# A change to a kernel

A Trainium2 kernel in Tile. Each change is traced through the code before it is run; then its result is given, and at the end why.

## The inputs

The reference program's inputs, by name, type and shape:

~~~text
L0_attn_x: float32 [8, 512, 256]
L0_attn_w_gate: float32 [256, 4]
L0_attn_w_q: float32 [256, 128]
L0_attn_w_k: float32 [4, 256, 128]
L0_attn_w_v: float32 [4, 256, 256]
L0_attn_w_gk1: float32 [4, 256, 16]
L0_attn_w_gk2: float32 [4, 16, 128]
L0_attn_b_gk: float32 [4, 128]
L0_attn_w_ks: float32 [256, 128]
L0_attn_w_vs: float32 [256, 256]
L0_attn_w_gk1s: float32 [256, 16]
L0_attn_w_gk2s: float32 [16, 128]
L0_attn_b_gks: float32 [128]
L0_attn_w_g: float32 [256, 256]
L0_attn_w_o: float32 [256, 256]
L0_attn_norm_w: float32 [64]
L0_ffn_Ws: float32 [256, 8]
L0_ffn_bs: float32 [8]
L0_ffn_W1: float32 [8, 256, 1024]
L0_ffn_b1: float32 [8, 1024]
L0_ffn_W2: float32 [8, 1024, 256]
L0_ffn_b2: float32 [8, 256]
~~~

## The kernel

This version passes the check below. Parts that the changes do not touch are left out, as marked.

~~~python
from contextlib import ExitStack
import concourse.bass as bass
import concourse.tile as tile
from concourse import mybir
from concourse._compat import with_exitstack
F32 = mybir.dt.float32
I32 = mybir.dt.int32
BF16 = mybir.dt.bfloat16
AF = mybir.ActivationFunctionType
ALU = mybir.AluOpType
AX = mybir.AxisListType
P = 128
B, S, D = 8, 512, 256
# ... lines 14 to 18 left out
DK, DV = H * HK, H * HV
# ... lines 20 to 144 left out
):
# ... lines 146 to 153 left out
        psum["acc"] = way_ctx.enter_context(tc.tile_pool(name=f"acc{way}", bufs=2, space=PSUM))
# ... lines 155 to 159 left out
        return psum["acc"].tile([P, 512], F32, tag="acc", name=name)
# ... lines 161 to 406 left out
    def attention_by_chunks():
        with ExitStack() as actx:
            wc = actx.enter_context(tc.tile_pool(name="wc", bufs=1))
# ... lines 410 to 416 left out
            at = wc.tile([P, NCH // 2, H, CH], F32, name="at")
            vbuf = [wc.tile([P, NC, 2, DV], F32, name=f"vals{i}") for i in range(2)]
            wms = [wc.tile([P, HV, NCH], F32, name=f"wm{i}") for i in range(NG)]
            zero = vbuf[0][CH : CH + 1, 0, 0, :]
            def zeros(t):
                for i in range(2):
                    nc.gpsimd.memset(t[(1 - i) * CH : (2 - i) * CH, :, i, :], 0.0)
# ... lines 424 to 448 left out
            def low_rank_memories():
                tp = bank("w1t_m")
                for k in range(2):
                    nc.tensor.transpose(
                        tp[: ML, k * P : (k + 1) * P], wgk1[:, k, :M, :].rearrange("p m r -> p (m r)"), ident
                    )
                w1t = up.tile([ML, 2 * P], F32, tag="w1t", name="w1t_m")
                nc.scalar.copy(w1t, tp[: ML, : 2 * P])
                for k in range(2):
                    fp_ = bank(f"wgkp_m{k}")
                    nc.tensor.matmul(
                        fp_,
                        lhsT=w1t[:, k * P : (k + 1) * P],
                        rhs=wgk2m.rearrange("p m f -> p (m f)"),
                        start=True,
                        stop=True,
                    )
                    nc.scalar.copy(wgk[:, k, :M, :], fp_.rearrange("p (m f) -> p m f", m=M))
# ... lines 467 to 481 left out
            def a_moments(b):
                state[b]["of_a"] = moments(sp, state[b]["x"], f"a{b}")
            def a_rows(b):
                q = state[b]
                q["xn"] = bp.tile([P, NC, D], F32, tag="xn", name=f"xn_{b}")
                normalised(q["x"], q["xn"], *q["of_a"])
                q["xrows"] = dpool.tile([1 + S, D], F32, name=f"xrows_{b}")
                nc.sync.dma_start(out=q["xrows"][0:1, :], in_=zero)
                nc.sync.dma_start(out=q["xrows"][1:, :].rearrange("(c p) d -> p c d", p=P), in_=q["xn"])
                q["yrows"] = dpool.tile([1 + M * CAP, DV], F32, name=f"yrows_{b}")
                nc.sync.dma_start(out=q["yrows"][0:1, :], in_=zero)
            def a_turned(b, pair=True):
                q = state[b]
                q["xT"] = bp.tile([P, 2, S], F32, tag="xT", bufs=4, name=f"xnT_{b}")
                turned(q["xT"], q["xn"], f"a{b}", pair)
# ... lines 497 to 526 left out
            def chosen(b):
                q = state[b]
                lg_in = q["gate"][:, :, DV:]
                mx = sp.tile([P, NC], F32, tag="mx", name=f"mx_{b}")
                nc.vector.tensor_reduce(mx, lg_in, AX.X, ALU.max)
                lg = sp.tile([P, NC, M], F32, tag="lg", name=f"lg_{b}")
                nc.vector.tensor_tensor(lg, lg_in, mx.unsqueeze(2).to_broadcast([P, NC, M]), ALU.subtract)
                nc.vector.tensor_scalar(lg, lg, LN_TINY, None, ALU.max)
                q["ex"] = sp.tile([P, NC, M], F32, tag="ex", name=f"ex_{b}")
                nc.scalar.activation(q["ex"], lg, AF.Exp)
                other = lg.unsqueeze(2).to_broadcast([P, NC, M, M])
                own = lg.unsqueeze(3).to_broadcast([P, NC, M, M])
                ahead = sp.tile([P, NC, M, M], F32, tag="ahead", bufs=1, name=f"ahead_{b}")
                tie = sp.tile([P, NC, M, M], F32, tag="tie", bufs=1, name=f"tie_{b}")
                nc.vector.tensor_tensor(ahead, other, own, ALU.is_gt)
                nc.vector.tensor_tensor(tie, other, own, ALU.is_equal)
                lower = C("lower").unsqueeze(1).to_broadcast([P, NC, M * M])
                nc.vector.tensor_tensor(
                    tie.rearrange("p c m j -> p c (m j)"), tie.rearrange("p c m j -> p c (m j)"), lower, ALU.mult
                )
                nc.vector.tensor_tensor(ahead, ahead, tie, ALU.add)
                sel = q["sel"] = sp.tile([P, NC, M], F32, tag="sel", name=f"sel_{b}")
                nc.vector.tensor_reduce(sel, ahead, AX.X, ALU.add)
                nc.vector.tensor_scalar(sel, sel, 1.5, None, ALU.is_lt)
                later = q["later"] = sp.tile([P, NC, M], F32, tag="later", name=f"later_{b}")
                nc.vector.memset(later[:, NC - 1, :], 0.0)
                for c in range(NC - 2, -1, -1):
                    nc.vector.tensor_tensor(later[:, c, :], later[:, c + 1, :], sel[:, c + 1, :], ALU.add)
# ... lines 555 to 636 left out
            def kept_tokens(b, *pairs):
                q = state[b]
                for n in pairs:
                    if n % 2 == 0:
                        q["xc", n // 2] = bp.tile([P, NC, D], F32, tag="xc", name=f"xc_{b}_{n // 2}")
                    src = bp.tile([P, 2], I32, tag="src", bufs=4, name=f"src_{b}_{n}")
                    nc.vector.tensor_copy(src, q["src_f"][:, 2 * n : 2 * n + 2])
                    for i in range(2):
                        gathered(q["xc", n // 2][:, 2 * (n % 2) + i, :], q["xrows"], src[:, i : i + 1])
# ... lines 646 to 828 left out
            class Group:
# ... lines 830 to 849 left out
                def tokens(self):
                    u = self.u
                    if self.gi == 0:
                        return
                    self.xT = bp.tile([P, 2, S], F32, tag="xT", bufs=4, name=f"xcT_{u}")
                    turned(self.xT, state[self.b]["xc", self.gi - 1], f"c{u}", False)
                def gates(self):
                    u = self.u
                    if self.gi == 0:
                        self.xT = state[self.b]["xT"]
                    zp = self.projected(lambda k, m: wgk[:, k, m, :], "zp", False)
                    self.az = az = up.tile([P, S], F32, tag="az", bufs=1, name=f"az_{u}")
                    self.rz = rz = up.tile([P, S], F32, tag="rz", bufs=1, name=f"rz_{u}")
                    for m, ts in self.mems:
                        nc.scalar.activation(az[:, ts], zp[:, ts], AF.Abs, bias=bgk[:, m : m + 1])
                        nc.scalar.activation(rz[:, ts], zp[:, ts], AF.Relu, bias=nbgk[:, m : m + 1], scale=-1.0)
                def logs(self):
                    nc.scalar.activation(self.az, self.az, AF.Exp, scale=-1.0)
                    nc.scalar.activation(self.az, self.az, AF.Ln, bias=1.0)
                def values(self):
                    self.vals = vbuf[self.i % 2]
                    for i in range(NC // 2):
                        vp = acc_bank(f"vp_{self.u}_{i}")
                        for j in range(2):
                            n = 2 * i + j
                            m = self.mems[n * len(self.mems) // NC][0]
                            for k in range(2):
                                nc.tensor.matmul(
                                    vp[:, j * DV : (j + 1) * DV],
                                    lhsT=self.xT[:, k, n * P : (n + 1) * P],
                                    rhs=wv[:, k, m, :],
                                    start=(k == 0),
                                    stop=(k == 1),
                                )
                        for j in range(2):
                            js = slice(j * CH, (j + 1) * CH)
                            nc.scalar.copy(
                                self.vals[js, 2 * i : 2 * i + 2, j, :], vp[js, :].rearrange("p (c f) -> p c f", c=2)
                            )
# ... lines 889 to 979 left out
                                lhsT=kn[:, p * P + h * HK : p * P + (h + 1) * HK],
                                rhs=vals[:, p, :, h * HV : (h + 1) * HV],
                                start=True,
                                stop=True,
                            )
                    us = up.tile([P, HV, NCH], F32, tag="us", bufs=1, name=f"us_{u}")
                    nc.vector.tensor_tensor_scan(
                        us.rearrange("p v c -> p (v c)"),
                        kv,
                        self.wm.rearrange("p v c -> p (v c)"),
                        0.0,
                        ALU.add,
                        ALU.mult,
                    )
                    self.st = up.tile([P, NCH, 2, HV], F32, tag="st", bufs=1, name=f"st_{u}")
                    for i in range(2):
                        nc.scalar.activation(
                            self.st[:, :, i, :], us.rearrange("p v c -> p c v"), AF.Copy, scale=C("odd")[:, i : i + 1]
                        )
                def carried(self):
                    u, b, gi = self.u, self.b, self.gi
                    if self.sums:
                        for g in range(2):
                            nc.tensor.matmul(
                                self.op[g],
                                lhsT=ident,
                                rhs=state[b]["ysum"][:, :, g * P : (g + 1) * P],
                                start=False,
                                stop=False,
                                skip_group_check=True,
                            )
                    for c in (c for run in self.runs for c in run[1:]):
                        for g in range(2):
                            hs = slice(g * P // 2, (g + 1) * P // 2)
                            nc.tensor.matmul(
                                self.op[g][self.half(g, c), c // 2, :],
                                lhsT=self.qa[hs, c * CH : (c + 1) * CH],
                                rhs=self.st[hs, c - 1].rearrange("p i v -> p (i v)"),
                                start=False,
                                stop=True,
                                skip_group_check=True,
                            )
                    if self.sums:
                        state[b]["op"] = self.op
                        return
                    og = bp.tile([P, NC, DV], F32, tag="o_s" if gi == 0 else "o_m", name=f"o_{u}")
                    nc.scalar.copy(og[:, :, :P], self.op[0])
                    for i in range(2):
                        nc.vector.tensor_copy(og[i * CH : (i + 1) * CH, :, P:], self.op[1][self.half(1, i)])
                    if gi == 0:
                        state[b]["o"] = og
                        return
                    nc.sync.dma_start(
                        out=state[b]["yrows"][1 + (gi - 1) * S : 1 + gi * S, :].rearrange("(n p) f -> p n f", p=P), in_=og
                    )
            def weight_square(n):
                w = wq if n == 2 * NS else (wk, wv)[n % 2][:, :, n // 2, :]
                size = 2 * (DV if n % 2 and n < 2 * NS else DK)
                sq = up.tile([P, 2 * DV], F32, tag="og", name=f"wsq_{n}")
                sqv = sq[:, :size].rearrange("p (k f) -> p k f", k=2)
                nc.scalar.activation(sqv, w, AF.Square, accum_out=squares[:, n : n + 1])
            kinds = [(b, gi) for b in range(B - 2) for gi in range(NG)]
            kinds += [(b, gi) for b in (B - 2, B - 1) for gi in (1, 2)] + [(B - 2, 0), (B - 1, 0)]
            groups = [Group(i, *kind) for i, kind in enumerate(kinds)]
            n_groups = len(groups)
            slots = {}
            def put(i, slot, rank, fn, *args):
                slots.setdefault((i, slot), []).append((rank, fn, args))
            def run(i, slot):
                for _, fn, args in sorted(slots.pop((i, slot), []), key=lambda w: w[0]):
                    fn(*args)
            def at_group(b, gi):
                return kinds.index((b, gi))
            for g in groups[2:]:
                put(g.i - 2, "B", 0, g.tokens)
            for n in range(2 * NS + 1):
                put(n + 1, "X", 9, weight_square, n)
            for b in range(1, B):
                i = at_group(b, 1) - 1
                if b > 1:
# ... lines 1060 to 1066 stand in the diff
                put(i - 2, "V", 0, placed, b)
                put(i - 2, "D", 0, who_product, b)
                put(i - 2, "S", 0, own_rows, b)
                put(i - 2, "Y", 0, spread_product, b)
                put(i - 2, "W", 1, kept_rows, b)
                put(i - 2, "W", 1, kept_tokens, b, 0)
                put(i - 2, "W", 6, kept_tokens, b, 1)
                put(i - 1, "V", 3, kept_tokens, b, 2)
                put(i - 1, "W", 0, kept_tokens, b, 3)
                put(i - 2, "W", 5, output_places, b)
                for n in range(2):
                    put(NG * b - 2, "X", 2, silu_log, b, n)
                    put(NG * b - 2, "W", 7, silu_sum, b, n)
                    put(NG * b - 1, "X", 2, silu_exp, b, n)
                    put(NG * b - 1, "W", 1, silu, b, n)
            for b in range(B):
                i = at_group(b, 2)
                put(i, "W", 8, outputs_of, b, 0)
                put(i + 1, "V", 3, outputs_of, b, 1)
                put(i + 1, "X", 0, outputs_of, b, 2)
                put(i + 1, "Y", 1, outputs_of, b, 3)
                if b < B - 2:
                    put(i + 1, "W", 4, combined, b)
                    put(i + 2, "V", 1, o_norms, b)
                    put(i + 2, "W", 2, o_gated, b)
                    put(i + 3, "A", 1, o_turned, b)
                    put(i + 3, "B", 2, o_projected, b)
                    put(i + 3, "X" if b == B - 4 else "W", 2, residual, b)
                    put(i + 3, "W", 3, f_moments, b)
                    put(i + 4, "W", 0, f_rows, b)
                    put(i + 5, "A", 0, f_turned, b)
                    put(i + 5, "B", 2, f_logits, b)
                    put(i + 5, "W", 0, f_exps, b)
                    put(i + 5, "W", 3, f_shares, b)
            b, i = B - 2, at_group(B - 2, 0)
            put(i - 1, "W", 5, y_sums, b, 0, 1)
            put(i, "V", 0, y_sums, b, 2, 3)
            put(i, "W", 1, squares_and_gates, b)
            put(i + 1, "B", 0, o_norms, b)
            put(i + 1, "B", 1, y_sums, B - 1, 0, 1)
            put(i + 1, "S", 0, y_sums, B - 1, 2, 3)
            put(i + 1, "S", 1, o_scaled, b)
            def in_turn(g):
                i = g.i
                n = groups[i + 1] if i + 1 < n_groups else None
                if i > 0:
                    if n:
                        n.gates()
                    run(i, "A")
                    if n:
                        n.logs()
                        n.values()
# ... lines 1119 to 1146 stand in the diff
                    n.keys_and_queries()
                if n:
                    n.heads_apart()
                run(i, "W")
            with tc.manual_schedule():
                g = groups[0]
                xt = state[0]["x"] = xp.tile([P, NC, D], F32, tag="x", name="x_0")
                xv = x[0].rearrange("(c p) d -> p c d", p=P)
                nc.sync.dma_start(out=xt[:, :2, :], in_=xv[:, :2, :])
                nc.scalar.dma_start(out=xt[:, 2:, :], in_=xv[:, 2:, :])
                load_constants((0, P))
                load_shared_weights()
                load_values_and_keys(M)
                load_constants((P, n_first))
                nc.sync.dma_start(out=wq, in_=w_q.rearrange("(k p) f -> p k f", p=P))
                nc.scalar.preload_act_table_set("natural_log_exp_and_others")
                nc.gpsimd.memset(mhalf, -0.5)
                nc.gpsimd.memset(wgk2m, 0.0)
                load_low_ranks()
                zeros(vbuf[0])
                low_rank_shared()
                a_moments(0)
                biases()
                load(1)
                for m in range(M):
                    load_values_and_keys(m)
                a_rows(0)
                nc.sync.dma_start(out=keep, in_=pairs[:, KEEP_CH:])
                load_last_weights()
# ... lines 1176 to 1205 stand in the diff
                nc.vector.tensor_copy(b1s, b1p[:, : E * NF])
                put(0, "W", 6, output_places, 0)
                for n in range(2):
                    put(0, "X", 1, silu_log, 0, n)
                    put(0, "W", 7, silu_sum, 0, n)
                    put(1, "X", 0, silu_exp, 0, n)
                    put(1, "X", 1, silu, 0, n)
                for g in groups:
                    in_turn(g)
                assert not slots
                for b, work in (
                    (B - 1, squares_and_gates),
                    (B - 2, o_turned),
                    (B - 2, o_projected),
                    (B - 1, o_norms),
                    (B - 2, residual),
                    (B - 2, f_moments),
                    (B - 1, o_scaled),
                    (B - 1, o_turned),
                    (B - 2, f_rows),
                    (B - 2, f_turned),
                    (B - 1, o_projected),
                    (B - 2, f_logits),
                    (B - 1, residual),
                    (B - 1, f_moments),
                    (B - 2, f_exps),
                    (B - 1, f_rows),
                    (B - 2, f_shares),
                    (B - 1, f_turned),
                    (B - 1, f_logits),
                    (B - 1, f_exps),
                    (B - 1, f_shares),
                ):
                    for j in HALVES:
                        work(b, range(j, j + 1))
    def attention_by_blocks():
        with ExitStack() as actx:
            wb_ = actx.enter_context(tc.tile_pool(name="wb", bufs=1))
            bp = actx.enter_context(tc.tile_pool(name="bpb", bufs=2))
            sp = actx.enter_context(tc.tile_pool(name="spb", bufs=2))
            up = actx.enter_context(tc.tile_pool(name="upb", bufs=1))
            xp = actx.enter_context(tc.tile_pool(name="xpb", bufs=3))
            xs = {0: load_x(xp, 0)}
            wgk2b = wb_.tile([ONE_ROW + 1, NS, DK], F32, name="wgk2b")
            nc.gpsimd.memset(wgk2b, 0.0)
            for m in range(NS):
                up2, bias = (w_gk2[m], b_gk[m : m + 1, :]) if m < M else (w_gk2s, b_gks.unsqueeze(0))
                nc.scalar.dma_start(out=wgk2b[m * LOW : (m + 1) * LOW, m, :], in_=up2)
                nc.scalar.dma_start(out=wgk2b[ONE_ROW : ONE_ROW + 1, m, :], in_=bias)
            more = wb_.tile([P, P + DV], F32, name="more")
            nc.sync.dma_start(out=more, in_=consts[:, n_first:])
            cum_c, heads_c = more[:, :P], more[:, P:]
            keep_b = wb_.tile([P, KEEP_CH], I32, name="keep_b")
            nc.scalar.dma_start(out=keep_b, in_=pairs[:, :KEEP_CH])
            n_at, n_q = 3, 2
            at = [wb_.tile([P, H, P], F32, name=f"atb{i}") for i in range(n_at)]
            qbd = [wb_.tile([P, H, S], F32, name=f"qbd{i}") for i in range(n_q)]
            low_t = [wb_.tile([ONE_ROW + 1, S], F32, name=f"low_t{i}") for i in range(2)]
            for t in at + qbd + low_t:
                nc.gpsimd.memset(t, 0.0)
            for t in low_t:
                nc.gpsimd.memset(t[ONE_ROW : ONE_ROW + 1, :], 1.0)
            n_used = 0
            for b in range(B):
                if b + 1 < B:
                    xs[b + 1] = load_x(xp, b + 1)
                xt = xs.pop(b)
                xn = bp.tile([P, NC, D], F32, tag="xn", name=f"xnb_{b}")
                layernorm(sp, xt, xn, f"ab{b}")
                xnT = bp.tile([P, 2, S], F32, tag="xnT", name=f"xnTb_{b}")
                transposed(xnT, xn, f"ab{b}")
                gate, lg = gate_and_logits(bp, sp, up, b, xnT)
                kept, rw, _ = routing(sp, b, lg)
                kept16 = sp.tile([P, NC, M], F32, tag="kept16", name=f"kept16_{b}")
                nc.vector.tensor_scalar(kept16, kept, 1.0 / GATE_NORM, None, ALU.mult)
                qp = bank(f"qp_{b}")
                for k in range(2):
                    nc.tensor.matmul(qp, lhsT=wq[:, k, :], rhs=xnT[:, k, :], start=(k == 0), stop=(k == 1))
                qs = bp.tile([P, S], F32, tag="qs", name=f"qs_{b}")
                nc.scalar.copy(qs, qp)
# ... lines 1286 to 1475 left out
    def experts(way, beside=None):
        with ExitStack() as ectx:
# ... lines 1478 to 1503 left out
            nc.vector.tensor_copy(same, C("same"))
# ... lines 1505 to 1670 left out
            def add_to_tokens(e, j, y):
# ... lines 1672 to 1679 left out
                for k in range(j):
                    tc.declare_no_dep(ins, added[e, k], reason="tokens of one expert differ")
# ... lines 1682 to 1806 left out
~~~

## The check

Each version is built for the chip and then run in the instruction-level simulator with its race detector on. The run must end, and the outputs must be finite and agree with the reference within bounds. A version can fail by a data race, a semaphore race, a deadlock, NaN or inf, wrong values, a read of memory that it has not written, or a refusal by the build. The simulator fills memory that was never written with NaN and refuses most reads of bytes that still belong to an earlier tile. Tile gives a tile its slot at its first write; tiles of one tag take their slots in the order in which the code first writes them, while other ready work may be reordered; a deadlock over slots is found when the kernel is built.

## Change 1, to the kernel above

~~~diff
--- before.py
+++ after.py
@@ -1060,7 +1060,8 @@
                     put(i - 6, "W", 1, load, b)
                     put(i - 5, "W", 4, a_moments, b)
                     put(i - 5, "W", 9, a_rows, b)
-                put(i - 3, "A", 0, a_turned, b, b < B - 1)
+                if b > 1:
+                    put(i - 3, "A", 0, a_turned, b, b < B - 1)
                 put(i - 3, "B", 1, gate_products, b)
                 put(i - 3, "W", 2, chosen, b)
                 put(i - 2, "A", 1, counted, b)
@@ -1119,28 +1120,29 @@
                     run(i, "V")
                 g.scores()
                 g.turned_keys()
+                if i == 0:
+                    n.tokens()
+                run(i, "B")
                 if i > 0:
-                    run(i, "B")
                     if n:
                         n.decay_sums()
                         n.decays()
                     run(i, "X")
                 g.direct()
                 run(i, "D")
+                if i == 0:
+                    n.gates()
                 g.states()
+                if i == 0:
+                    n.logs()
                 run(i, "S")
                 if i > 0 and n:
                     n.keys_and_queries()
                 run(i, "Y")
                 g.carried()
                 if i == 0:
-                    run(i, "A")
-                    n.tokens()
-                    n.gates()
-                    n.logs()
                     n.values()
                     run(i, "V")
-                    run(i, "B")
                     n.decay_sums()
                     n.decays()
                     run(i, "X")
@@ -1176,30 +1178,30 @@
                 nc.gpsimd.memset(at, 0.0)
                 for t in wms:
                     nc.gpsimd.memset(t, 0.0)
-                zeros(vbuf[1])
-                low_rank_memories()
                 a_turned(0)
                 g.gates()
                 gate_products(0)
                 g.logs()
-                chosen(0)
                 nc.vector.tensor_scalar(row_of, C("token")[:, :NC], 1.0, None, ALU.add)
                 nc.vector.tensor_scalar(wq, wq, HK**-0.5, None, ALU.mult)
+                a_moments(1)
+                zeros(vbuf[1])
+                a_rows(1)
+                chosen(0)
+                low_rank_memories()
                 counted(0)
-                g.values()
                 g.decay_sums()
                 placed(0)
+                a_turned(1)
                 who_product(0)
                 own_rows(0)
                 spread_product(0)
                 g.decays()
                 kept_rows(0)
-                kept_tokens(0, 0, 1)
+                kept_tokens(0, 0, 1, 2, 3)
                 g.keys_and_queries()
                 g.heads_apart()
-                a_moments(1)
-                kept_tokens(0, 2, 3)
-                a_rows(1)
+                g.values()
                 nc.vector.tensor_scalar(wo, wo, nw, None, ALU.mult)
                 b1p = bank("b1p")
                 nc.tensor.transpose(b1p[:, : E * NF], b1r, ident[: E * NF, : E * NF])
~~~

### Trace

1. The diff in order.
   - Hunk 1: `a_turned` is put at `(i - 3, "A")` only for `b > 1`. It touches the slot table, tag `xT` (bufs=4) and `xn`.
   - Hunk 2, in `in_turn`: `run(i, "B")` now also runs here for i = 0, with `n.tokens()` before it. For i = 0, `n.gates()` goes before `g.states()` and `n.logs()` after it. `run(0, "A")` and the late `run(0, "B")` go. It touches tags `xT`, `az`, `rz` and the `zp` PSUM bank.
   - Hunk 3, prologue: `zeros(vbuf[1])`, `low_rank_memories()`, `chosen(0)`, `a_moments(1)`, `a_rows(1)`, `g.values()` and the token gathers move, and `a_turned(1)` is added. It touches `vbuf`, `wgk`, `w1t`, `xn`, `xrows`, `yrows`, `xc`, `src` and the acc banks.
   - No engine, operand, shape or tile size changes.

2. Is any slot left unrun, so that `assert not slots` fires? `kinds` gives three groups per sample: (0,0)=0, (0,1)=1, (0,2)=2, (1,0)=3, (1,1)=4. For b=1, i = 4-1 = 3, so the old `a_turned` sat at (0,"A"); it is now skipped. The other "A" puts are `counted` at (1,"A") for b=1, `a_turned` for b=2 at (3,"A") since i=6, `o_turned` at i+3=5 for b=0, and `f_turned` at 7. None is at 0, and groups with i > 0 still call `run(i, "A")`. Nothing remains at (0,"A").

3. The "B" slot. At i=0 it holds `groups[2].tokens` (rank 0) and `gate_products(1)` (rank 1). It is popped once, by the new call. For i > 0 the call lies at the same place as before, ahead of `if n:`, the last group included. `gate_products(1)` needs sample 1's transposed rows, and `a_turned(1)` now runs in the prologue. `a_rows(1)` creates `q["xn"]` before that, and `a_moments(1)` creates `of_a` before `a_rows(1)`; `load(1)` is earlier still. The default `pair=True` equals the old argument `1 < B - 1`.

4. Can tag `xT` deadlock with four slots? Old first writes: xnT_0, xnT_1, xcT of group 1, xcT of group 2. New: `a_turned(0)`, `a_turned(1)`, `n.tokens()`, `groups[2].tokens`, which is the same order. The fifth is `groups[4].tokens` at (2,"B"); `groups[3].tokens` returns at once. By then xnT_0 has had its readers: `gate_products(0)`, `g.gates`, `g.keys_and_queries` and `g.values`, all in the prologue. A slot is free. A later one, `a_turned(2)` at (3,"A"), can follow group 1's last read of its tile. The tag holds.

5. Does `n.tokens()` find its input? It reads `state[0]["xc", 0]`. `kept_tokens(0, 0, 1, 2, 3)` allocates `xc` at n=0 and n=2, and gathers pairs 0, 1 into the first and 2, 3 into the second. All eight [P, D] pieces are written before `in_turn(groups[0])`. `src` has four buffers for four tiles. `kept_rows(0)` still comes just before.

6. `a_rows(1)` now precedes `chosen(0)` and the gathers from `xrows_0`. Could `xrows_1` or `yrows_1` need sample 0's slot? In the steady part `a_rows(b)` is at (3b-5,"W",9), while `kept_tokens(b-1, 2)` is at (3b-4,"V"). So rows of b are created while rows of b-1 still have gathers to come, for example `a_rows(2)` at (1,"W") before `kept_tokens(1, 2)` at (2,"V"). Two such tiles must therefore fit together. `xn_1` is needed only by its DMA and `a_turned(1)`; `xn_0` had its last printed reader in `a_turned(0)`.

7. The zero row. `a_rows` reads `zero = vbuf[0][CH : CH + 1, 0, 0, :]`. `zeros(vbuf[0])` with i=0 clears partitions 64..127 of half 0 before `a_rows(0)`. `values` writes `vals[js, ..., j, :]`: partitions 0..63 for j=0 and 64..127 for j=1. Partition 64 of half 0 is never overwritten, so moving `g.values()` past `a_rows(1)` is harmless.

8. `vbuf[1]` is cleared in the prologue, and `n.values()` for group 1 is at the end of `in_turn(groups[0])`. Every byte is written before group 1 reads it. `g.values()` fills `vbuf[0]` before group 0's `direct` and `states`; of the lines between its old and new place, only `decay_sums`, `decays`, `keys_and_queries` and `heads_apart` belong to the group, and their bodies are left out, but for i > 0 they too are distinct from the value product. It takes two acc banks for i = 0, 1, each released by its copies before group 0 reaches `direct`.

9. `low_rank_memories()` writes `wgk[:, k, :M, :]`. Does `g.gates()`, now earlier, read it unwritten? Group 0 is the shared group and `low_rank_shared()` has run; its `mems` line is left out, but the name and the prior order of the shared work point to index M. The memory entries are first needed by `n.gates()` for group 1, after the function. The tags of `wgk1` and `wgk2m` are left out, so a slot shared with a tile first written in between cannot be tested.

10. `n.gates()` between `run(0, "D")` and `g.states()`: does `az`/`rz` with bufs=1 block? For i > 0, `n.gates()` precedes every in-turn stage of g, including `scores`, `direct`, `states` and `carried`. So g's az and rz are not needed by those stages; group 0's decays are done in the prologue. az_1 stays live from here to `n.decays()`, and `states` and `carried` allocate `us`, `st` and `og`, not az.

11. The PSUM bank of `zp`: `self.op` is two banks read last in `carried`. If `projected(..., "zp", False)` took an acc bank while both are held, the slots would deadlock. The body of `projected` and the place where op is allocated are left out. PSUM users such as `spread_product` run between `direct` and `carried`, and `keys_and_queries` of the next group does too at i > 0, so general banks exist in that window. Nothing printed puts zp in acc; `values` names `acc_bank` explicitly. Open, not a finding.

12. Would zp's accumulation disturb op's? The Trainium skill's PSUM page says that a start clears bits over its own 2 KiB bank only. Two live tiles never share a bank, so op's later `start=False` products in `carried` still add.

13. `n.logs()` after `g.states()` acts in place on az after `n.gates()` wrote it; `n.decay_sums()` comes later at i = 0. `run(0, "V")` has no entries: `placed` begins at (1,"V"). `silu_log(0)` at (0,"X") still follows `gate_products(1)`, as before, so gate tiles are created in the old relative order.

14. `a_turned(1)` sits between `placed(0)` and `who_product(0)`. In later turns those are split by `scores`, `turned_keys` and slot B work, which need banks too, so results carried over do not exhaust the pool. Dependencies on tiles are ordered by Tile itself; no manual dependency exemption is added.

15. Weighing: no printed line gives a missing writer, a leftover slot or a circular wait. The riskiest new access is group 1's `zp`, `az` and `rz` while `self.op` is open; `az` and `rz` are closed by the steady order `n.gates()` before `g.scores()`, while zp's bank rests on unseen lines. Second is the longer life of `wgk1`. The forecast is that the version passes, with slot deadlock as the main alternative.

Verdict before the run: it passes the check (chance of passing: 80 in 100).

### Result

The version passed the check.

## Why change 1 passed

A near version deadlocked:

~~~text
DeadlockException: Deadlock detected!
Tile vp_0_1_0_572 (needed by I-573, InstMatmult from kernel.py::877) is waiting for a slot of tag 'acc' of pool 'acc' (bufs=2); all of that tag's slots are held by op_0_0_0_503, op_0_0_1_504.
If the tiles on a line above must be live at the same time, raise bufs= for their tag or give some of them another tag.
  line 1805, in kernel: with _tile.TileContext(nc) as tc:
~~~

From that version to this one:

~~~diff
--- before.py
+++ after.py
@@ -1136,5 +1136,4 @@
                 if i == 0:
                     n.logs()
-                    n.values()
                 run(i, "S")
                 if i > 0 and n:
@@ -1143,4 +1142,5 @@
                 g.carried()
                 if i == 0:
+                    n.values()
                     run(i, "V")
                     n.decay_sums()
~~~

`acc` is the tight resource: its pool is opened with `bufs=2`, and `values` takes `acc_bank(f"vp_{self.u}_{i}")` twice (NC // 2 = 2). Group 0's `self.op[0]` and `self.op[1]` hold both slots until `carried` adds its last products and copies them out with `nc.scalar.copy(og[:, :, :P], self.op[0])` and `nc.vector.tensor_copy(...)`.

This change moves `n.gates()` and `n.logs()` of group 1 ahead of `g.carried()` at i = 0 but leaves `n.values()` after it, so the vp tiles get slots that op has freed. The near version had `n.values()` straight after `n.logs()`, before `g.carried()`. Its message names that wait: `vp_0_1_0_572` needs a slot of tag `acc`, and `op_0_0_0_503` and `op_0_0_1_504` hold all of them. Inside `tc.manual_schedule()` each engine keeps the written order, and the last products into op, which the readers that would free op need, come later in the code, behind that first matmul, so the wait closes on itself. The difference between the two versions is only the place of `n.values()`.

For i > 0, `n.values()` stands before `g.scores()`; that op is not yet held there is likely, since its allocation is not printed. The slot count comes from the code, and the held slots from the message.

On a chip. No chip run of this version is shown, and a pass in the simulator leaves that open.

The trace in hindsight. The forecast was right. The nearest to the cause is step 11, which saw that both `acc` slots are held by op until `carried` and that a tile taken from that pool in between would deadlock. It asked this only of `zp`. Step 8 gave group 0's two vp tiles their slots, but treated group 1's `n.values()`, the real user, only for `vbuf[1]`; that it must not stand while op holds both `acc` slots was never said. Steps 9, 11 and 14 rested on left-out bodies. The pass settles the doubts about zp's bank, the longer life of `wgk1` and the bank supply as far as the check goes. The near message also lists only the two op tiles as holders of `acc`.

To carry over. When work of the next group is moved ahead of the current group's last stage, list for each moved call the PSUM tag it takes and who holds that tag's slots there. With two `acc` slots and the engines held to the written order, a call that needs an `acc` slot must not stand between the point where the two accumulators take both and the last products added to them, which the copies that empty them need.
